# A change to a kernel

A Trainium2 kernel in raw Bass. Each change is traced through the code before it is run; then its result is given, and at the end why.

## The inputs

From the reference program:

~~~python
kernel_name = 'mk_flamingo_gated_d2_seqx_r8_c8ef26'
~~~

The reference program's inputs, by name, type and shape:

~~~text
x: float32 [64, 64, 128]
ctx_2048: float32 [64, 64, 256]
mask_BxS2_if0: int32 [64, 64]
g_xattn: float32 [2]
g_ffn: float32 [2]
L0_xattn_w_qkv: float32 [384, 128]
L0_xattn_w_proj: float32 [128, 128]
L0_xattn_b_proj: float32 [128]
L0_ffn_gate_w: float32 [128, 8]
L0_ffn_sh_gate: float32 [128, 256]
L0_ffn_sh_up: float32 [128, 256]
L0_ffn_sh_down: float32 [256, 128]
L0_ffn_rt_gate: float32 [8, 128, 256]
L0_ffn_rt_up: float32 [8, 128, 256]
L0_ffn_rt_down: float32 [8, 256, 128]
L1_xattn_W_in: float32 [128, 128]
L1_xattn_b_in: float32 [128]
L1_xattn_g_res: float32 [128]
L1_xattn_g_init: float32 [256]
L1_ffn_router_w: float32 [8, 128]
L1_ffn_router_b: float32 [8]
L1_ffn_expert_w: float32 [8, 128, 128]
L1_ffn_expert_b: float32 [8, 128]
~~~

## The kernel

This version passes the check below. Parts that the changes do not touch are left out, as marked.

~~~python
from contextlib import ExitStack
import numpy as np
import concourse.bass as bass
from concourse import mybir
F32 = mybir.dt.float32
F16 = mybir.dt.float16
BF16 = mybir.dt.bfloat16
I32 = mybir.dt.int32
U32 = mybir.dt.uint32
ALU = mybir.AluOpType
ACT = mybir.ActivationFunctionType
AX = mybir.AxisListType
ds = bass.ds
P = 128
CREDIT = 2
TURN = 4
EPS = 1e-5
class Tile:
    def __init__(self, n, turn=None, unroll=TURN):
        self.n, self.turn = n, turn
        self.t = n if turn is None else n + unroll * turn
        self.pair = n // 2 if turn is None else n // 2 + unroll // 2 * turn
        self.quad = n // 4 if turn is None else n // 4 + turn
        self.par, self.slot = n % 2, n % 4
    def cols(self, width):
        return ds(self.t * width, width)
    def done(self, per_tile=1, event=0):
        return (self.t + CREDIT) * per_tile + event + 1
    def freed(self, per_tile=1, event=0, back=None):
        back = CREDIT * per_tile if back is None else back
        return (self.t + CREDIT) * per_tile + event + 1 - back
    def quad_done(self, per_quad=1, event=0):
        return (self.quad + 1) * per_quad + event + 1
# ... lines 34 to 41 stand in the diff
        if lead:
            lead(s)
        peeled(s)
        if early:
            early(s)
    if before_loop:
        before_loop()
    with eng.Fori(0, (tiles - first) // unroll) as turn:
        for k in range(unroll):
            step(lambda lag: Tile(first + k - lag, turn, unroll))
    for s in range(tiles, tiles + depth):
        peeled(s)
        if drain:
            drain(s - tiles)
def walk_flat(tiles, depth, step):
    for s in range(tiles + depth):
        step(lambda lag: Tile(s - lag) if 0 <= s - lag < tiles else None)
def flamingo_gated_two_layers(nc, x, ctx_k, ctx_v_swapped, consts, gates, w_qkv, w_proj, b_proj, gate_w,
                              sh_gate_up, sh_down, rt_gate_up, rt_down, patch_mask, w_in, b_in, g_res, g_init,
                              router_w, router_b, expert_w, expert_b, out):
    NT = x.shape[1] // P
    D = P
    H, HD = 16, 8
    HG, G = 4, 4
    SEQ = 64
    E = 8
# ... lines 68 to 73 stand in the diff
    EARLY = NC // 2
    LAGS = 6
    REGION = NT * P + P
    SPARE = NS - NT
    DW = D + 1
    AHEAD = 3
    with ExitStack() as ctx:
        def sb(name, shape, dt=F32):
            return ctx.enter_context(nc.sbuf_tensor(name, shape, dt))
        def sem(name):
            return ctx.enter_context(nc.semaphore(name))
        X = sb("X", [P, NT * D])
        CK = sb("CK", [P, NT * D])
        CV = sb("CV", [P, NT * D])
        VALL = sb("VALL", [P, NT * DW])
        CW = [P, P, P, P, E, E, NS, 1, SEQ, TURN * E, HG]
        CO = [sum(CW[:i]) for i in range(len(CW))]
        cst = sb("cst", [P, sum(CW)])
        identf, upper, ones, decay, exp_no, exp_no8, tile_start, patch_no, place_no, regions, in_group = (
            cst[:, o:o + w] for o, w in zip(CO, CW))
        ident16 = sb("ident16", [P, P], F16)
        halfneg = sb("halfneg", [P, 1])
        epsc = sb("epsc", [P, 1])
        gate = sb("gate", [P, 4])
        tgate = sb("tgate", [P, 4])
        wqkv = sb("wqkv", [P, 3 * D])
        wproj = sb("wproj", [P, D])
        bproj = sb("bproj", [P, D])
        st = sb("st", [P, 2, 6])
        mv = sb("mv", [P, 2, 2])
# ... lines 104 to 135 left out
        before = sb("before", [P, 1, E], BF16)
# ... lines 137 to 146 left out
        tcmp = spare[:, 512:512 + NS * E].rearrange("p (s e) -> p s e", e=E)
        tjump = spare[:, 832:832 + NS * E].rearrange("p (s e) -> p s e", e=E)
        texpf = sb("texpf", [P, NS])
        texp = sb("texp", [P, NS // 4], I32)
        rowf = sb("rowf", [P, NS])
        rows_of = sb("rows_of", [P, NS], I32)
# ... lines 153 to 184 left out
        minus = sb("minus", [P, 2])
        halves = sb("halves", [P, 2])
        ve2 = sb("ve2", [P, 2])
        xr = sb("xr", [P, 2, D])
        xrT = sb("xrT", [P, 2, P])
        str_ = sb("str_", [P, 2, 6])
        rstdr = sb("rstdr", [P, NT])
        mv2 = sb("mv2", [P, 2, 2])
        xnT4 = sb("xnT4", [P, 4, P])
        hn, hnT = on, onT
        hp = sg
        dp = pexp[:, 0:2, :]
        late_sg = spare[:, 512:512 + 2 * 512].rearrange("p (i t) -> p i t", i=2)
        def shared_act(c, i):
            return pexp[:, 2 * (c % 2) + i, :] if c < EARLY else pexp[:, 2 + i, :]
        def shared_sg(c, i):
            return sg[:, i, :] if c < EARLY else late_sg[:, i, :]
        def gate_bank(c, i):
            return 2 * i if c < EARLY else 4
        def down_bank(c):
            return 4 + c % 2 if c < EARLY else 6
        pick = zeros[:, 0:2 * CT * P].rearrange("p (s t) -> p s t", s=2)
        plug = XNT[:, 0:NT * SEQ]
        DP = CV
        rbs = sb("rbs", [P, E], BF16)
        mx8 = sb("mx8", [P, 2, 8])
        ix8 = sb("ix8", [P, 2, 8], U32)
        picked = sb("picked", [P, 2, 2, E], F16)
        mask1 = sb("mask1", [P, 2, 3 * 32], F16)
        mask1T = sb("mask1T", [3 * 32, 2, P], BF16)
# ... lines 215 to 221 stand in the diff
            pitch = (H + 1) * 32
            flat = stack[:, par].rearrange("p w h c -> p (w h c)")[:, w * pitch:]
            if w == 2:
                return flat[:, 0:H * 32].rearrange("p (h c) -> p h c", c=32)[:, :, col:col + width]
            rows = flat[:, col:col + 2 * (pitch + step)].rearrange("p (w x) -> p w x", w=2)
            return rows[:, :, 0:H * 32].rearrange("p w (h c) -> p w h c", c=32)[:, :, :, 0:width]
        def twice_over(src):
            return src.unsqueeze(2).to_broadcast([P, H, 2, HD])
        def own_half(slot):
            return ktp[:, slot].rearrange("p (b x) -> p b x", b=2)[:, :, 0:G * P].rearrange("p b (g t) -> p b g t", g=G)[:, :, :, 0:SEQ]
        def ctx_half(slot):
            skewed = ktp[:, slot, SEQ:SEQ + 2 * 7 * SEQ].rearrange("p (b k t) -> p b k t", b=2, t=SEQ)
            return skewed[:, :, 0:7:2, :]
        def by_seq(bank):
            return bank.rearrange("p (g b t) -> p b g t", g=G, b=2)
        def bank16(b):
            return PS[:, b, :].bitcast(F16)
        TILE_CHUNKS = [(0, 2), (2, 8), (8, NT)]
        x_in = [sem(f"x_in{c}") for c in range(3)]
        ck_in = [sem(f"ck_in{c}") for c in range(3)]
        cv_in = [sem(f"cv_in{c}") for c in range(3)]
        consts_in = sem("consts_in")
        weights_in = sem("weights_in")
        weights_ready = sem("weights_ready")
        pool_consts = sem("pool_consts")
        gates_ready = sem("gates_ready")
        names = ("stats moments normed var_eps rstd_ready bias_added hi_ready v_kept lo_ready "
                 "ctx_hi v_half ctx_stacked xnT_done qkv_done xnT_kept qk_turned ctx_turned q_kept q_spread "
                 "k_kept ctx_kept scored maxed max_turned max_kept scored_t exped v_spread averaged "
                 "o_kept o_turned recip_ready o_normed on_turned on_kept projected x_updated")
        S = {n: sem("a_" + n) for n in names.split()}
# ... lines 253 to 280 left out
        stored = [sem(f"stored{c}") for c in range(4)]
# ... lines 282 to 297 left out
        def arrived(eng, sems, tile):
            if tile is not None and tile.turn is None:
                for c, (lo, _) in enumerate(TILE_CHUNKS):
# ... lines 301 to 310 left out
        def _(sp):
            sp.dma_start(X[:, 0:2 * D], x[:, 0:2 * D]).then_inc(x_in[0], 16)
            sp.dma_start(cst[:], consts).then_inc(consts_in, 16)
            sp.dma_start(CK[:, 0:2 * D], ctx_k[:, 0:2 * D]).then_inc(ck_in[0], 16)
            sp.dma_start(wqkv[:], w_qkv).then_inc(weights_in, 16)
            sp.dma_start(gate[:], gates).then_inc(consts_in, 16)
            sp.dma_start(pm_i[:], patch_mask).then_inc(mask_in, 16)
            sp.dma_start(wproj[:], w_proj).then_inc(weights_in, 16)
            sp.dma_start(bproj[:], b_proj).then_inc(weights_in, 16)
            sp.dma_start(gatew[:], gate_w).then_inc(weights_in, 16)
            for c in range(3):
                lo, hi = TILE_CHUNKS[c]
                if c:
                    sp.dma_start(X[:, lo * D:hi * D], x[:, lo * D:hi * D]).then_inc(x_in[c], 16)
                    sp.dma_start(CK[:, lo * D:hi * D], ctx_k[:, lo * D:hi * D]).then_inc(ck_in[c], 16)
                sp.dma_start(CV[:, lo * D:hi * D], ctx_v_swapped[:, lo * D:hi * D]).then_inc(cv_in[c], 16)
            for dst, src in ((shgu, sh_gate_up),):
                sp.dma_start(dst[:], src).then_inc(more_in, 16)
            def step(stage):
                a = stage(3)
                if a:
                    sp.wait_ge(S["max_kept"], a.done())
                    for hg in range(HG):
                        sp.dma_start(qbd[32 * hg + 24:32 * hg + 25, a.slot, :, hg, :],
                                     mT[HG * hg:HG * hg + G, a.par, :]).then_inc(shift_placed[a.par], 16)
            walk(sp, NT, LAGS, step)
            sp.wait_ge(tails_known, 1)
            for e in range(E):
                tail = sp.value_load(cnti[0:1, 0, e:e + 1], min_val=0, max_val=ROWS - P)
                sp.dma_start(sorted_x[ds(tail, P)], zeros[:, 0:DW]).then_inc(tails_zero, 16)
            sp.wait_ge(rows_known, 1)
            sp.wait_ge(spare_zero, 16)
            sp.wait_ge(tails_zero, 16 * E)
            sp.wait_ge(scattered, 16 * NT)
            def load_and_store(stage):
                l, d = stage(0), stage(7)
                if l:
                    if not (l.turn is None and l.n < 4):
                        sp.wait_ge(S["e_acted"], l.freed(back=4))
                    row = sp.value_load(rows_of[0:1, ds(l.t, 1)], min_val=0, max_val=ROWS - P)
                    sp.dma_start(xs[:, l.slot, :], sorted_x[ds(row, P)]).then_inc(xs_in[l.slot], 16)
# ... lines 352 to 358 stand in the diff
                    sp.wait_ge(S["l_out_ready"], o.done())
                    sp.dma_start(out[:, o.cols(D)], X[:, o.cols(D)]).then_inc(out_done, 16)
            walk(sp, NT, 12, store_out)
            sp.wait_ge(out_done, 16 * NT)
        @block.gpsimd
        def _(pool):
            credit(pool, ("rstd_ready", 1), ("var_eps", 1), ("bias_added", 1), ("v_spread", 1),
                   ("v_half", 1), ("r_copied", 1), ("r_var_eps", 1),
                   ("r_kept", 1))
            quad_credit(pool, ("k_score", 1), ("k_summed", 3))
            credit(pool, *((n, 1) for n in "l_x2 l_vars l_roots l_means l_shifts l_added".split()))
            pool.memset(halfneg[:], -0.5)
            pool.memset(epsc[:], EPS)
            pool.memset(two_eps[:, 0:1], EPS * EPS / (1 + EPS))
            pool.memset(two_eps[:, 1:2], EPS)
            pool.memset(minus[:], -1.0)
            pool.memset(halves[:], -0.5)
            pool.memset(b1[:], 0.0)
            pool.memset(stack[:], 0.0)
            pool.memset(vp[:], 1.0).then_inc(pool_consts, 1)
            pool.wait_ge(pool_consts, 1)
            pool.memset(stack[:, :, 1:3, 0:H, 24:25], 1.0)
            pool.memset(zeros[:], 0.0).then_inc(pool_consts, 1)
            pool.wait_ge(pool_consts, 2)
            late_loads = ((shd, sh_down), (rdn, rt_down), (w1, expert_w), (winT, w_in), (gres, g_res),
                          (rw1, router_w), (rb1, router_b), *((b1[32 * k:32 * k + E], expert_b) for k in range(3)),
                          *((ginit4[:, q * D:q * D + D], g_init) for q in range(CT)),
                          *((binB4[:, q * D:q * D + D], b_in) for q in range(CT)), (rgu, rt_gate_up))
            def step(stage):
                l, f, a, m, c, k, e, o = (stage(i) for i in (0, 1, 4, 7, 9, 13, 14, 16))
# ... lines 389 to 396 left out
                if a:
# ... lines 398 to 402 left out
                    for half in range(2):
                        if half:
# ... lines 405 to 407 left out
                        rows = slice(64 * half, 64 * half + 64)
                        pool.tensor_copy(vp[rows, a.par, half, :, 0:HD],
                                         XN2[rows, a.t, 0:D].rearrange("p (h d) -> p h d", h=H))
                        pool.tensor_copy(vp[rows, a.par, 1 - half, :, 0:HD],
                                         CV[rows, a.cols(D)].rearrange("p (h d) -> p h d", h=H))\
                            .then_inc(S["v_spread" if half else "v_half"], 1)
# ... lines 414 to 421 left out
                if f:
                    pool.wait_ge(S["normed"], f.done())
                    if f.turn is None and f.n == 0:
# ... lines 425 to 449 left out
                    for dst, src in late_loads[2 * l.n - 4:2 * l.n - 2]:
                        pool.dma_start(dst[:], src).then_inc(late_in, 16)
                    if l.n == 2:
                        pool.dma_start(sorted_x[E * REGION:ROWS].rearrange("(p r) d -> p (r d)", p=P), zeros[:])\
                            .then_inc(spare_zero, 16)
            walk_flat(NT, 16, step)
            pool.wait_ge(plug_step, 2)
            pool.dma_start(plugs, pm[:, 3, :]).then_inc(plug_out, 16)
            pool.wait_ge(plug_out, 16)
            pool.wait_ge(S["h_lifted"], Tile(EARLY - 1).done(2, 1))
            for q in range(PAIRS):
                rows = slice(SEQ * q, SEQ * q + SEQ)
                pool.dma_start(plug[rows].rearrange("p (t s) -> p t s", t=NT),
                               plugs.rearrange("(t q) s -> q t s", q=PAIRS)[q:q + 1].to_broadcast([SEQ, NT, SEQ]))\
                    .then_inc(plug_in, 16)
            pool.wait_ge(sq_summed, 2 * NC + 2)
            for q in range(PAIRS):
                pool.dma_start(ssv[SEQ * q:SEQ * q + SEQ, 1, :], ssv[SEQ * (1 - q):SEQ * (2 - q), 0, :])\
                    .then_inc(swap_in, 16)
            pool.wait_ge(swap_in, 32)
            pool.tensor_tensor(crms[:], ssk[:], ssv[:, 1, :], ALU.add).then_inc(crms_step, 1)
            pool.wait_ge(crms_step, 1)
            pool.tensor_scalar(crms[:], crms[:], 0.5 / D, EPS, ALU.mult, ALU.add).then_inc(crms_step, 1)
            pool.wait_ge(crms_step, 2)
            for part in (slice(0, 2 * CT), slice(2 * CT, NT)):
                columns = part.stop - part.start
                pool.tensor_tensor(crms[:, part], crms[:, part], halfneg[:].to_broadcast([P, columns]), ALU.pow)\
                    .then_inc(crms_step, 1)
            def gather(t):
                pool.indirect_dma_start(out=XN2[:, t, 0:D], out_offset=None, in_=sorted_y,
# ... lines 480 to 487 stand in the diff
                x, v, f, a = (stage(i) for i in (0, 2, 4, 6))
                if x:
                    if x.t + AHEAD < NT:
                        gather(x.t + AHEAD)
                    if x.slot == 0:
                        pool.wait_ge(S["h_added"], Tile(x.quad).done())
                    pool.wait_ge(y_in[x.slot], 16 * (x.quad + 1))
                    pool.tensor_tensor(X[:, x.cols(D)], X[:, x.cols(D)], XN2[:, x.t, 0:D], ALU.add)\
                        .then_inc(S["l_x2"], 1)
                if v or a:
                    turn = v.done() if v else a.done() + 4
                    both = slice(0 if v else 1, 2 if a else 1)
                    par = (v or a).par
                    if v:
                        pool.wait_ge(S["l_moments"], v.done())
                        pool.wait_ge(S["l_hn_ready"], v.freed())
                    if a:
                        pool.wait_ge(S["l_moments2"], a.done())
                        pool.wait_ge(S["l_normed"], a.freed())
                    pool.tensor_tensor(vv[:, par, both], mm[:, par, both, 1], two_eps[:, both], ALU.add)\
                        .then_inc(S["l_vars"], 1)
                    pool.tensor_tensor(nm[:, par, both], mm[:, par, both, 0], minus[:, both], ALU.mult)\
                        .then_inc(S["l_means"], 1)
                    pool.wait_ge(S["l_vars"], turn)
                    pool.tensor_tensor(roots[:, par, both], vv[:, par, both], halves[:, both], ALU.pow)\
                        .then_inc(S["l_roots"], 1)
                    pool.wait_ge(S["l_means"], turn)
                    pool.wait_ge(S["l_roots"], turn)
                    pool.tensor_tensor(shifts[:, par, both], nm[:, par, both], roots[:, par, both], ALU.mult)\
                        .then_inc(S["l_shifts"], 1)
                if f:
                    pool.wait_ge(S["l_hn_ready"], f.done())
                    if f.slot == 0:
                        pool.wait_ge(S["c_put"], Tile(f.quad).done())
# ... lines 522 to 525 left out
        def _(act):
# ... lines 527 to 544 left out
            def step(stage):
# ... lines 546 to 567 left out
                if w:
                    if not (w.turn is None and w.n < 2):
# ... lines 570 to 589 left out
                if l:
                    if l.turn is None and l.n == 0:
# ... lines 592 to 601 left out
            def shared_gate(c, i):
                act.wait_ge(S["h_lifted"], Tile(c).done(2, i))
                act.wait_ge(S["h_acted"], Tile(c).freed(2, i, back=2))
# ... lines 605 to 607 left out
            def gates_in_drain(k):
                if k == 5:
                    act.wait_ge(S["o_turned"], Tile(NT - 1).done())
                    shared_gate(0, 0)
                elif k == 6:
                    shared_gate(0, 1)
                    shared_gate(1, 0)
                elif k == 7:
                    shared_gate(1, 1)
                    act.wait_ge(late_in, 16 * 19)
                    scaled_by_gate(rdn[:, 0:512], 2)
                elif k == 8:
                    shared_gate(2, 0)
                    scaled_by_gate(rdn[:, 512:1024], 2)
                elif k == 9:
                    shared_gate(2, 1)
                    scaled_by_gate(rdn[:, 1024:1536], 2)
                elif k == 10:
                    shared_gate(3, 0)
                    scaled_by_gate(rdn[:, 1536:2048], 2)
                elif k == 11:
                    shared_gate(3, 1)
            walk(act, NT, 12, step, lambda: act.wait_ge(ck_in[2], 16), drain=gates_in_drain)
            act.wait_ge(S["h_acted"], Tile(EARLY - 1).done(2, 1))
            def sorted_step(stage):
                l, f, s, a = stage(0), stage(2), stage(3), stage(4)
                if s:
                    act.wait_ge(S["e_acted"], s.freed())
                    act.wait_ge(S["e_lifted"], s.done())
                    nc.scalar.activation(sg[:, s.par, 0:FF], PS[:, 2 + s.par, 0:FF], ACT.Silu,
                                         scale=xs[:, s.slot, D:DW]).then_inc(S["e_gated"], 1)
                if f:
                    act.wait_ge(S["e_lifted"], f.freed())
                    act.wait_ge(S["e_turned"], f.done())
                    nc.scalar.copy(xsT[:, f.par, :], PS[:, f.par, 0:P]).then_inc(S["e_turned_kept"], 1)
                if a:
# ... lines 644 to 663 stand in the diff
                for q in range(CT):
                    t = CT * c + q
                    last = nc.scalar.activation(hp[:, l.par, q * D:q * D + D], CK[:, t * D:t * D + D], ACT.Copy,
                                                scale=crms[:, t:t + 1])
                last.then_inc(S["c_hp_ready"], 1)
            def filling(s):
                if s + 1 < NC:
                    patches(s + 1)
                if s < NC:
                    shared_gate(EARLY + s // 2, s % 2)
            patches(0)
            def last_step(stage):
                l, f, n, b, m = (stage(i) for i in (3, 4, 7, 8, 10))
                if l:
                    act.wait_ge(S["l_hnT_done"], l.freed())
                    act.wait_ge(S["l_shifts"], l.done())
                    nc.scalar.activation(hn[:, l.par, :], X[:, l.cols(D)], ACT.Identity,
                                         bias=shifts[:, l.par, 0:1], scale=roots[:, l.par, 0:1]).then_inc(S["l_hn_ready"], 1)
                if n:
                    act.wait_ge(S["l_xnT_done"], n.freed())
                    act.wait_ge(S["l_shifts"], n.done() + 4)
                    nc.scalar.activation(xn[:, n.par, :], X[:, n.cols(D)], ACT.Identity, bias=shifts[:, n.par, 1:2],
                                         scale=roots[:, n.par, 1:2]).then_inc(S["l_normed"], 1)
                if f:
                    act.wait_ge(S["l_mixed"], f.freed())
                    act.wait_ge(S["l_hnT_done"], f.done())
                    nc.scalar.copy(hnT[:, f.par, :], PS[:, 0, 0:P]).then_inc(S["l_hnT_kept"], 1)
                if b:
                    if not (b.turn is None and b.n < 2):
                        act.wait_ge(S["l_masked"], b.freed(back=4))
# ... lines 694 to 699 left out
            walk(act, NT, 12, last_step, early=filling)
        @block.vector
        def _(dve):
# ... lines 703 to 706 left out
            credit(dve, ("h_acted", 2), ("h_added", 1), ("e_acted", 1), ("e_kept", 1),
# ... lines 708 to 763 left out
            def step(stage):
# ... lines 765 to 781 left out
                if l and l.turn is None and l.n == 6:
# ... lines 783 to 835 left out
            def shared_product(c, i):
                if i == 0:
                    dve.wait_ge(S["h_down"], Tile(c).freed(back=2 if c < EARLY else 1))
                dve.wait_ge(S["h_gated"], Tile(c).done(2, i))
                dve.tensor_tensor(shared_act(c, i), PS[:, gate_bank(c, i) + 1, :], shared_sg(c, i), ALU.mult)\
                    .then_inc(S["h_acted"], 1)
            def shared_add(c):
                dve.wait_ge(S["h_down"], Tile(c).done())
                xc = X[:, c * CT * D:(c + 1) * CT * D]
                dve.tensor_tensor(xc, PS[:, down_bank(c), :], xc, ALU.add).then_inc(S["h_added"], 1)
            def products_in_drain(k):
# ... lines 847 to 849 left out
                elif k == 5:
                    dve.wait_ge(S["averaged"], Tile(NT - 1).done(4, 3))
                    shared_product(0, 0)
                elif k == 6:
                    shared_product(0, 1)
                elif k == 7:
# ... lines 856 to 858 left out
                elif k == 8:
                    shared_product(2, 0)
                elif k == 9:
                    shared_product(2, 1)
                    shared_add(1)
                elif k == 10:
                    shared_product(3, 0)
                elif k == 11:
                    shared_product(3, 1)
                    shared_add(2)
            walk(dve, NT, 13, step, lambda: dve.wait_ge(x_in[2], 16), drain=products_in_drain)
# ... lines 870 to 883 left out
            then(dve.tensor_tensor(tcmp[:], tile_start.unsqueeze(2).to_broadcast([P, NS, E]),
                                   cnt[:, 2, :].unsqueeze(1).to_broadcast([P, NS, E]), ALU.is_ge))
            then(dve.tensor_tensor(tjump[:], tcmp[:], cnt[:, 3, :].unsqueeze(1).to_broadcast([P, NS, E]), ALU.mult))
# ... lines 887 to 908 left out
                    .then_inc(ends_here, 1)
            def any_of_half(w, seen):
                dve.wait_ge(ends_here, seen)
                into = pcmp[:, :, 0:w] if w > 1 else pm[:, 1, :].unsqueeze(2)
                dve.tensor_tensor(into, pcmp[:, :, 0:w], pcmp[:, :, w:2 * w], ALU.max).then_inc(ends_here, 1)
            def boundaries():
                dve.wait_ge(ends_here, 10)
                dve.tensor_tensor_scan(pm[:, 2, :], onesf[0:SEQ, 0:SEQ], pm[:, 1, :], -1.0, ALU.mult, ALU.add)\
                    .then_inc(plug_step, 1)
                dve.wait_ge(plug_step, 1)
                dve.tensor_scalar(pm[:, 3, :], pm[:, 2, :], 0.0, float(SEQ - 1), ALU.max, ALU.min).then_inc(plug_step, 1)
            def split_router_bias():
                dve.memset(rbs[:], 0.0).then_inc(bias_ready, 1)
                dve.tensor_scalar(rb1[:], rb1[:], 1.0 / 32, None, ALU.mult).then_inc(bias_ready, 1)
                dve.wait_ge(bias_ready, 2)
                dve.tensor_copy(rbs[0:32], rb1[0:32]).then_inc(bias_ready, 1)
                for rows, had in ((slice(32, 64), 3), (slice(64, 96), 6)):
                    dve.tensor_copy(rbs[rows], rb1[rows]).then_inc(bias_ready, 1)
                    dve.wait_ge(bias_ready, had + 1)
                    dve.tensor_tensor(rb1[rows], rb1[rows], rbs[rows], ALU.subtract).then_inc(bias_ready, 1)
                    dve.wait_ge(bias_ready, had + 2)
                    dve.tensor_copy(rbs[rows], rb1[rows]).then_inc(bias_ready, 1)
                rows = slice(64, 96)
                dve.wait_ge(bias_ready, 9)
                dve.tensor_tensor(rb1[rows], rb1[rows], rbs[rows], ALU.subtract).then_inc(bias_ready, 1)
                dve.wait_ge(bias_ready, 10)
                dve.tensor_copy(rbs[rows], rb1[rows]).then_inc(bias_ready, 1)
            def plugs_early(s):
                if s < 4:
                    all_pairs(s)
# ... lines 939 to 953 stand in the diff
                    dve.tensor_copy(b1s[:], b1[:]).then_inc(bias_ready, 1)
                    dve.tensor_scalar(winT[:], winT[:], gres[:], tgate[:, 1:2], ALU.mult, ALU.mult)\
                        .then_inc(bias_ready, 1)
                    mid, low = slice(32, 64), slice(64, 96)
                    dve.wait_ge(bias_ready, 15)
                    dve.tensor_tensor(b1[:], b1[:], b1s[:], ALU.subtract).then_inc(bias_ready, 1)
                    dve.wait_ge(bias_ready, 16)
                    dve.tensor_copy(b1s[mid], b1[mid]).then_inc(bias_ready, 1)
                    dve.tensor_copy(b1s[low], b1[low]).then_inc(bias_ready, 1)
                    dve.wait_ge(bias_ready, 18)
                    dve.tensor_tensor(b1[low], b1[low], b1s[low], ALU.subtract).then_inc(bias_ready, 1)
                    dve.wait_ge(bias_ready, 19)
                    dve.tensor_copy(b1s[low], b1[low]).then_inc(bias_ready, 1)
            def sorted_step(stage):
                l, s, d = stage(0), stage(3), stage(6)
                if d:
                    dve.wait_ge(S["e_down"], d.done())
                    if not (d.turn is None and d.n < 4):
                        dve.wait_ge(stored[d.slot], 16 * d.quad)
                    dve.tensor_copy(YS[:, d.slot, :], PS[:, 6 + d.par, 0:D]).then_inc(S["e_kept"], 1)
                if s:
                    dve.wait_ge(S["e_act_turned"], s.freed())
                    dve.wait_ge(S["e_gated"], s.done())
# ... lines 977 to 989 stand in the diff
                    dve.wait_ge(plug_in, 32)
                    dve.wait_ge(spare_zero, 16)
                    dve.wait_ge(tails_zero, 16 * E)
                dve.wait_ge(S["c_placed"], l.freed())
                for q in range(PAIRS):
                    rows = slice(SEQ * q, SEQ * q + SEQ)
                    last = dve.tensor_scalar(
                        pick[rows, l.par, :].rearrange("p (t s) -> p t s", t=CT)[:, :, SEQ * q:SEQ * q + SEQ],
                        plug[rows, c * CT * SEQ:(c + 1) * CT * SEQ].rearrange("p (t s) -> p t s", t=CT),
                        patch_no[rows], None, ALU.is_equal)
                last.then_inc(S["c_picked"], 1)
            def depooled(c):
# ... lines 1002 to 1008 stand in the diff
            def put_down(c):
                dve.wait_ge(S["c_placed"], Tile(c).done())
                dve.tensor_tensor(DP[:, c * CT * D:(c + 1) * CT * D], PS[:, 3, :], binB4[:], ALU.add)\
# ... lines 1012 to 1018 stand in the diff
                if s < NC:
                    depooled(s)
                    pick_plugs(s)
                if s % 2 == 0 and 2 <= s <= NC:
                    shared_add(EARLY + s // 2 - 1)
            def last_step(stage):
                w, a, r, m, o = (stage(i) for i in (1, 6, 9, 10, 12))
                if w:
                    dve.wait_ge(S["l_x2"], w.done())
                    dve.bn_stats(st[:, w.par, :], X[:, w.cols(D)]).then_inc(S["l_stats"], 1)
                if a:
                    dve.wait_ge(S["l_added"], a.done())
                    dve.wait_ge(S["l_mixed"], a.done())
                    dve.tensor_tensor(X[:, a.cols(D)], PS[:, 1, 0:D], X[:, a.cols(D)], ALU.add).then_inc(S["l_x3"], 1)
                if w:
                    dve.wait_ge(S["l_shifts"], w.freed())
                    dve.wait_ge(S["l_stats"], w.done())
                    dve.nop(nofuse=True)
                    dve.bn_aggr(mm[:, w.par, 0, :], st[:, w.par, :]).then_inc(S["l_moments"], 1)
                if a:
                    dve.wait_ge(S["l_x3"], a.done())
                    dve.nop(nofuse=True)
                    dve.bn_stats(str_[:, a.par, :], X[:, a.cols(D)]).then_inc(S["l_stats2"], 1)
                if r:
                    dve.wait_ge(S["l_routed"], r.done())
                    dve.nop(nofuse=True)
                    dve.max(mx8[:, r.par, :], PS[:, 3, 0:E]).then_inc(S["l_choice"], 1)
                if a:
                    dve.wait_ge(S["l_shifts"], a.freed() + 4)
# ... lines 1048 to 1078 left out
            walk(dve, NT, 12, last_step, early=filling)
        @block.tensor
        def _(pe):
# ... lines 1082 to 1085 left out
            credit(pe, *((n, 1) for n in ("h_down e_turned e_act_turned e_lifted e_down c_depooled c_placed l_hnT_done "
# ... lines 1087 to 1129 left out
            def shared_lift(c, i):
                if (c, i) == (0, 0):
                    pe.wait_ge(more_in, 16)
                    pe.wait_ge(S["maxed"], Tile(NT - 1).done(4, 3))
                    pe.wait_ge(S["exped"], Tile(NT - 1).done(4, 3))
                pe.wait_ge(S["r_xnT_kept"], Tile(CT * c + CT - 1).done())
                back = 2 if c < EARLY else 1
                pe.wait_ge(S["h_acted"], Tile(c).freed(2, i, back=back))
# ... lines 1138 to 1142 left out
            def shared_down(c):
                if c == 0:
                    pe.wait_ge(shd_ready, 1)
                    pe.wait_ge(S["v_kept"], Tile(NT - 1).done())
                    pe.wait_ge(S["lo_ready"], Tile(NT - 1).done())
                if c == 1:
                    pe.wait_ge(S["o_normed"], Tile(NT - 1).done())
                pe.wait_ge(S["h_acted"], Tile(c).done(2, 1))
                pe.wait_ge(S["h_added"], Tile(c).freed(back=2 if c < EARLY else 1))
# ... lines 1152 to 1157 left out
            def shared_in_drain(k):
# ... lines 1159 to 1161 left out
                elif k == 6:
                    shared_down(0)
                    shared_lift(1, 1)
                elif k == 7:
                    shared_lift(2, 0)
                    shared_down(1)
                elif k == 8:
                    shared_lift(2, 1)
                elif k == 9:
                    shared_lift(3, 0)
                elif k == 10:
                    shared_down(2)
                    shared_lift(3, 1)
                elif k == 12:
# ... lines 1176 to 1183 left out
            def step(stage):
# ... lines 1185 to 1210 left out
                if m and m.turn is None and m.n == NT - 1:
                    shared_lift(1, 0)
                if ro and ro.turn is None and ro.n == NT - 1:
# ... lines 1214 to 1283 left out
            walk(pe, NT, 13, step, drain=shared_in_drain)
# ... lines 1285 to 1288 left out
            pe.wait_ge(S["h_added"], Tile(EARLY - 1).done())
            def sorted_step(stage):
                f, s, a, b = (stage(i) for i in range(2, 6))
                if s:
                    e_lift = pe.snap(expert_of[s.slot], min_val=0, max_val=E - 1)
                    pe.wait_ge(S["e_acted"], s.freed())
                    pe.wait_ge(S["e_turned_kept"], s.done())
                    nc.tensor.matmul(PS[:, 2 + s.par, :], xsT[:, s.par, :], rgu[:, ds(e_lift * (2 * FF), 2 * FF)],
                                     start=True, stop=True).then_inc(S["e_lifted"], 1)
                if f:
                    pe.wait_ge(S["e_turned_kept"], f.freed())
                    pe.wait_ge(xs_in[f.slot], 16 * (f.quad + 1))
                    nc.tensor.transpose(PS[:, f.par, 0:P], xs[:, f.slot, 0:D], identf).then_inc(S["e_turned"], 1)
                if b:
                    e_down = pe.snap(expert_of[b.slot], min_val=0, max_val=E - 1)
                    pe.wait_ge(S["e_kept"], b.freed())
                    pe.wait_ge(S["e_act_kept"], b.done())
                    for i in range(2):
                        last = nc.tensor.matmul(PS[:, 6 + b.par, 0:D], act2T[:, b.par, i * P:i * P + P],
                                                rdn[:, ds(e_down * FF + i * D, D)], start=(i == 0), stop=(i == 1))
                    last.then_inc(S["e_down"], 1)
                if f:
                    if f.slot == 0:
                        pe.reg_mov(four_experts, pe.value_load(texp[0:1, ds(f.quad, 1)],
                                                               min_val=0, max_val=E ** 4 - 1))
                    four = pe.snap(four_experts, min_val=0, max_val=E ** 4 - 1)
                    pe.reg_mov(expert_of[f.slot], four // E ** f.slot % E)
                if a:
                    pe.wait_ge(S["e_act_kept"], a.freed())
                    pe.wait_ge(S["e_acted"], a.done())
                    for i in range(2):
# ... lines 1320 to 1327 stand in the diff
                pe.wait_ge(S["c_hp_ready"], f.done())
                nc.tensor.matmul(PS[:, 7, :], decay, hp[:, f.par, :], start=True, stop=True).then_inc(S["c_depooled"], 1)
            def place_patches(c):
                l = Tile(c)
                pe.wait_ge(S["c_put"], l.freed(back=1))
                pe.wait_ge(S["c_dp_kept"], l.done())
                pe.wait_ge(S["c_picked"], l.done())
                for q in range(CT):
                    at = slice(q * P, q * P + P)
                    last = nc.tensor.matmul(PS[:, 3, at], pick[:, l.par, at], dp[:, l.par, at], start=True, stop=True)
                last.then_inc(S["c_placed"], 1)
            def filling(s):
                if 1 <= s <= NC:
                    place_patches(s - 1)
                if s < NC:
                    depool(s)
                if s % 2 == 0 and 2 <= s <= NC:
                    shared_down(EARLY + s // 2 - 1)
                if s < NC:
                    shared_lift(EARLY + s // 2, s % 2)
                if s == NC + 1:
                    pe.wait_ge(S["c_put"], Tile(NC - 1).done())
                    pe.wait_ge(S["h_added"], Tile(NC - 1).done())
            pe.wait_ge(bias_ready, 20)
            pe.wait_ge(late_ready, 8)
            def last_step(stage):
                f, s, b, r, m, y = (stage(i) for i in (4, 5, 8, 9, 10, 11))
                if r:
                    pe.wait_ge(S["l_choice"], r.freed(4, 1, back=4))
                    pe.wait_ge(S["l_xnT_kept"], r.done())
# ... lines 1358 to 1397 left out
            walk(pe, NT, 12, last_step, lead=filling)
# ... lines 1399 to 1411 left out
def kernel(**inputs):
# ... lines 1413 to 1449 left out
    args = [nc.dram_tensor(k, v.shape, _mybir.dt.from_np(v.dtype), kind="ExternalInput").ap() for k, v in arrays.items()]
    args.append(nc.dram_tensor("out_dram", (128, nt * 128), _mybir.dt.float32, kind="ExternalOutput").ap())
# ... lines 1452 to 1454 left out
~~~

## The check

Each version is built for the chip and then run in the instruction-level simulator with its race detector on. The run must end, and the outputs must be finite and agree with the reference within bounds. A version can fail by a data race, a semaphore race, a deadlock, NaN or inf, wrong values, a read of memory that it has not written, or a refusal by the build. The simulator fills memory that was never written with NaN and refuses most reads of bytes that still belong to an earlier tile.

## Change 1, to the kernel above

~~~diff
--- before.py
+++ after.py
@@ -34,8 +34,8 @@
     def quad_freed(self, per_quad=1, event=0):
         return self.quad * per_quad + event + 1
 def walk(eng, tiles, depth, step, before_loop=None, unroll=TURN, lead=None, early=None, drain=None):
-    first = -(-depth // unroll) * unroll
-    assert tiles % unroll == 0 and tiles > first
+    first = depth + (tiles - depth) % unroll
+    assert tiles > first
     def peeled(s):
         step(lambda lag: Tile(s - lag) if 0 <= s - lag < tiles else None)
     for s in range(first):
@@ -68,6 +68,7 @@
     FF = 256
     PAIRS = P // SEQ
     NS = (NT * P + E * (P - 1)) // P
+    STEPS = NS
     NS += -NS % TURN
     CT = 4
     NC = NT // CT
@@ -215,7 +216,7 @@
         z = vp.rearrange("p s b h c -> p s (b h c)").rearrange("p s (e t) -> p s e t", e=E)
         ROWS = E * REGION + SPARE * P
         sorted_x = nc.dram_tensor("sorted_x", (ROWS, DW), F32).ap()
-        sorted_y = nc.dram_tensor("sorted_y", (NS * P, D), F32).ap()
+        sorted_y = nc.dram_tensor("sorted_y", (STEPS * P, D), F32).ap()
         plugs = nc.dram_tensor("plugs", (NT * PAIRS, SEQ), F32).ap()
         PS = ctx.enter_context(nc.psum_tensor("PS", [P, 8, 512], F32))
         def parts(par, w, col, step, width):
@@ -352,7 +353,7 @@
                 if d:
                     sp.wait_ge(S["e_kept"], d.done())
                     sp.dma_start(sorted_y[ds(d.t * P, P)], YS[:, d.slot, :]).then_inc(stored[d.slot], 16)
-            walk(sp, NS, 7, load_and_store)
+            walk(sp, STEPS, 7, load_and_store)
             def store_out(stage):
                 o = stage(12)
                 if o:
@@ -480,8 +481,8 @@
                                         in_offset=bass.IndirectOffsetOnAxis(ap=places[:, t:t + 1], axis=0))\
                     .then_inc(y_in[t % 4], 16)
             pool.wait_ge(places_known, 1)
-            for done in stored:
-                pool.wait_ge(done, 16 * (NS // 4))
+            for k, done in enumerate(stored):
+                pool.wait_ge(done, 16 * len(range(k, STEPS, 4)))
             for t in range(AHEAD):
                 gather(t)
             def last_step(stage):
@@ -644,20 +645,20 @@
                     act.wait_ge(S["e_down"], a.freed())
                     act.wait_ge(S["e_act_turned"], a.done())
                     nc.scalar.copy(act2T[:, a.par, :], PS[:, 4 + a.par, 0:FF]).then_inc(S["e_act_kept"], 1)
-                if l and l.turn is not None and l.par == 0:
-                    half = l.slot // 2
+                if l and l.turn is not None and l.par == 1:
+                    half = 1 if l.slot == 1 else 0
                     act.wait_ge(sq_summed, 2 * l.turn + half + 1)
                     nc.scalar.activation(squares[:, 2 * half + 1, :], (CK, CV)[half][:, ds(l.turn * (CT * D), CT * D)], ACT.Square)\
                         .then_inc(squared, 1)
             def gated_early(s):
                 if s < 4:
                     scaled_by_gate(*((ginit4[:], 1), (binB4[:], 1), (w1[:, 0:512], 3), (w1[:, 512:1024], 3))[s])
-            walk(act, NS, 7, sorted_step, early=gated_early)
+            walk(act, STEPS, 7, sorted_step, early=gated_early)
             def patches(c):
                 l = Tile(c)
                 if c == 0:
                     act.wait_ge(crms_step, 3)
-                    act.wait_ge(S["e_acted"], Tile(NS - 1).done())
+                    act.wait_ge(S["e_acted"], Tile(STEPS - 1).done())
                 if c == 2:
                     act.wait_ge(crms_step, 4)
                 act.wait_ge(S["c_depooled"], l.freed())
@@ -939,15 +940,14 @@
                 elif s == 4:
                     any_of_half(32, 4)
                     any_of_half(16, 5)
+                    any_of_half(8, 6)
                 elif s == 5:
-                    any_of_half(8, 6)
                     any_of_half(4, 7)
                     any_of_half(2, 8)
                     any_of_half(1, 9)
+                    boundaries()
                 elif s == 6:
-                    boundaries()
                     split_router_bias()
-                elif s == 7:
                     dve.tensor_scalar(b1[:], b1[:], tgate[0:3 * 32, 3:4], None, ALU.mult).then_inc(bias_ready, 1)
                     dve.tensor_scalar(gres[:], gres[:], (1 + EPS) ** -0.5, None, ALU.mult).then_inc(bias_ready, 1)
                     dve.wait_ge(bias_ready, 13)
@@ -977,13 +977,13 @@
                     dve.scalar_tensor_tensor(out=hact[:, s.par, 0, 0:FF], in0=PS[:, 2 + s.par, FF:2 * FF],
                                              scalar=xs[:, s.slot, D:DW], in1=sg[:, s.par, 0:FF],
                                              op0=ALU.mult, op1=ALU.mult).then_inc(S["e_acted"], 1)
-                if l and l.turn is not None and l.par == 1:
+                if l and l.turn is not None and l.par == 0:
                     half = l.slot // 2
                     dve.wait_ge(squared, 2 * l.turn + half + 1)
                     into = ssk[:, ds(l.turn * CT, CT)] if half == 0 else ssv[:, 0, ds(l.turn * CT, CT)]
                     dve.tensor_reduce(into, squares[:, 2 * half + 1, :].rearrange("p (t d) -> p t d", t=CT), AX.X, ALU.add)\
                         .then_inc(sq_summed, 1)
-            walk(dve, NS, 7, sorted_step, early=plugs_early)
+            walk(dve, STEPS, 7, sorted_step, early=plugs_early)
             def pick_plugs(c):
                 l = Tile(c)
                 if c == 0:
@@ -1002,7 +1002,7 @@
                 f = Tile(c)
                 if c == 0:
                     dve.wait_ge(late_ready, 6)
-                    dve.wait_ge(S["e_act_turned"], Tile(NS - 1).done())
+                    dve.wait_ge(S["e_act_turned"], Tile(STEPS - 1).done())
                 dve.wait_ge(S["c_placed"], f.freed())
                 dve.wait_ge(S["c_depooled"], f.done())
                 dve.tensor_tensor(dp[:, f.par, :], PS[:, 7, :], ginit4[:], ALU.mult).then_inc(S["c_dp_kept"], 1)
@@ -1012,7 +1012,7 @@
                     .then_inc(S["c_put"], 1)
             def filling(s):
                 if s == 0:
-                    dve.wait_ge(S["e_down"], Tile(NS - 1).done())
+                    dve.wait_ge(S["e_down"], Tile(STEPS - 1).done())
                 if 1 <= s <= NC:
                     shared_product(EARLY + (s - 1) // 2, (s - 1) % 2)
                     put_down(s - 1)
@@ -1320,8 +1320,8 @@
                         last = nc.tensor.transpose(PS[:, 4 + a.par, i * P:i * P + P],
                                                    hact[:, a.par, 0, i * P:i * P + P], identf)
                     last.then_inc(S["e_act_turned"], 1)
-            walk(pe, NS, 7, sorted_step)
-            pe.wait_ge(S["e_kept"], Tile(NS - 1).done())
+            walk(pe, STEPS, 7, sorted_step)
+            pe.wait_ge(S["e_kept"], Tile(STEPS - 1).done())
             def depool(c):
                 f = Tile(c)
                 pe.wait_ge(S["c_dp_kept"], f.freed(back=1))
~~~

### Trace

1. Hunks in order.
- `walk`: `first` becomes `depth + (tiles - depth) % unroll`; touches every walk.
- `STEPS` holds the unrounded `NS`; `sorted_y` shrinks to `STEPS * P` rows.
- SP, ACT, DVE and PE sorted walks run `STEPS` tiles; Pool waits on `stored[k]` per slot.
- ACT squares move to odd tiles with a new `half`; touches `squares`, `sq_summed`, `squared`.
- Waits on `e_acted`, `e_act_turned`, `e_down`, `e_kept` use `Tile(STEPS - 1)`.
- `plugs_early` packs s = 4..7 into 4..6; touches `ends_here`, `plug_step`, `bias_ready`.
- DVE reduces move to even tiles; touch `ssk`, `ssv`.

2. Sizes. `tcmp` spans `512:512 + NS * E` and `tjump` starts at 832; 320 / 8 gives NS = 40 if the two abut. With NT = 32: (4096 + 1016) // 128 = 39, rounded to 40. So STEPS = 39, NC = 8, EARLY = 4. The old walk had first = 8 and 8 turns; the new one has first = 7 + 32 % 4 = 7 and (39 − 7) // 4 = 8 turns. The loop covers tiles 7..38.

3. Other walks over NT = 32. Depth 12: 12 + 20 % 4 = 12, unchanged. Depth 13: 13 + 19 % 4 = 16, unchanged. Depth 6 (`LAGS`): 6 + 26 % 4 = 8, unchanged. Only the sorted walks shift.

4. `Tile` in the shifted loop. Stage tiles have n = 7 + k − lag, at least 0 for lag 7. `t = n + 4 * turn`, `quad = n // 4 + turn`, `slot = n % 4`: these equal t // 4 and t % 4 for any n. For `l`, k = 0..3 gives n = 7, 8, 9, 10, slots 3, 0, 1, 2, parities 1, 0, 1, 0. The guards `not (l.turn is None and l.n < 4)`: `d` at lag 6 now enters the loop with t = 1, 2, 3 on DVE and waits `stored[d.slot] >= 16 * d.quad` = 0, which holds at once. `l` at lag 0 with n < 4 stays peeled. On PE, `four_experts` is loaded when `f.slot == 0`; f = tile 5, 6, 7 in turn 0 use the value loaded for tile 4 at peeled step 6, held in the register. `texp` has NS // 4 = 10 entries and quad reaches 9. Indices are consistent.

5. `stored`. Tiles 0..38 give slots 0, 1, 2 ten stores and slot 3 nine; `len(range(k, 39, 4))` is 10, 10, 10, 9. The waits 160, 160, 160, 144 match. `sorted_y` holds 39 × 128 rows; the padded total cannot exceed 5112 // 128 = 39 tiles, so `places` stays inside. `rows_of` keeps 40 entries, read to 38. `Tile(38).done()` = 41 equals credit 2 plus 39 increments.

6. Squares order. ACT: k = 0 (slot 3) gives half 0, k = 2 (slot 1) gives half 1. DVE: k = 1 (slot 0) gives `0 // 2` = 0, k = 3 (slot 2) gives 1. This is the same k pattern as before: ACT at k = 0, 2 and DVE at k = 1, 3. ACT waits `sq_summed >= 2 * turn + half + 1`; Pool's `2 * NC + 2` = 18 equals 16 reduces plus a credit of 2. Turn 0 half 0 waits 1; turn 1 half 0 waits 3, the first reduce of half 0, which frees `squares[:, 1]`. Turn 7 half 1 waits 16, reduce number 14, the turn-6 half-1 read. Eight turns give 16 reduces, and columns `turn * 512` cover 4096. Counts hold.

7. Does the first Square come too early? It moves from step 8 to step 7 on ACT, after the waits of that step: `e_acted >= s.freed()` for s = tile 4, value 5, meaning tile 2 acted (formerly tile 3). `squares` is defined in left-out lines and may alias another buffer; `spare` holds `tcmp`, and `pcmp` may alias too. Those lines are left out. What the printed lines give: DVE runs `early(s)` after `peeled(s)`. Tile 2 acts at DVE step 5, after `early(0..4)`. Previously tile 3 acted at step 6, after `early(5)`, which held the last `pcmp` use, `any_of_half(1, 9)`.

8. That shift needs a closer look. `any_of_half` at s = 5 now runs widths 4, 2, 1 after `peeled(5)`, so after tile 2's `e_acted`. ACT's step 7 also waits `e_turned`, `e_down >= a.freed()` (a = tile 3, so tile 1 down) and `e_act_turned >= a.done()` for tile 3. PE's transpose for tile 3 waits `e_acted >= a.done()`, tile 3 acted. That product is issued at DVE step 6, after `early(5)`, whose `any_of_half(1, 9)` completion is waited by `dve.wait_ge(ends_here, 10)` in `boundaries()` before it. So the first Square follows every `pcmp` access. In the old code the same chain gave tile 4, after `early(6)`, which held `boundaries` (`pm`, `onesf`) and `split_router_bias`. The new code moves `boundaries` into s = 5, covered as shown: its scan is waited through `plug_step >= 1`. `split_router_bias` works on `rbs` (own tensor) and `rb1` (a loaded weight), no longer ordered before the first Square; `squares` aliasing them is not suggested by any printed line.

9. `plugs_early` counts. `ends_here` waits run 4, 5, 6 then 7, 8, 9, 10 in the same order. `bias_ready`: `split_router_bias` ends at 11, `b1` and `gres` give 13, `wait_ge(bias_ready, 13)`, then up to 20, met by PE's wait of 20. With first = 7, `early` runs for s = 0..6, so s == 6 is reached. ACT's `gated_early` uses s < 4.

10. Gated operands at s = 6. The `b1` scaling and `winT` product move one step earlier on DVE. They read `b1`, `gres`, `winT`, loaded by `late_loads` on `late_in`, and `tgate`. `split_router_bias` already ran at s = 6 and reads `rb1` from the same `late_in` without its own wait, so a wait on `late_in` precedes it in left-out lines; ACT's constant `16 * 19` exceeds the count 7 + 3 + 4 + 4 + 1 = 19 loads exactly by zero, so only the full count is a sound wait and it covers `b1`, `gres`, `winT`. New neighbours: `tensor_copy(rbs[rows], ...)` then `tensor_scalar(b1...)` touch different tensors, and both SBUF inputs of each two-input op start on the same rows. Increments 11 to 13 come from one engine, and the wait is for the full 13.

11. Deadlock? DVE k = 1 waits `squared`, from ACT k = 0, which depends on tile 3 acted (DVE step 6): earlier. ACT k = 2 waits a reduce from the prior turn. SP loads tile l after `e_acted` of l − 4 (lag 3, an earlier step). SP's store of tile 0 now sits in turn 0 at step 7, waiting `e_kept` from DVE step 6. No cycle appears. The drain runs s = 39..45, lag 7 reaching tile 38.

12. Dropped tile 39. It held only padding; `sorted_x` spare rows remain zeroed with `SPARE = NS - NT`, unchanged. The gather's source `sorted_y` is now fully written, 39 tiles.

13. Weighing. Counts, slots and parities agree across the four shifted walks. The riskiest new access is the first ACT Square into `squares` one step earlier; it is closed by `act.wait_ge(S["e_act_turned"], a.done())`, which chains through tile 3's `e_acted` behind the repacked s = 5 work. The version is forecast to pass.

Verdict before the run: it passes the check (chance of passing: 80 in 100).

### Result

The version passed the check. It also gave the right result on a Trainium2 chip.

## Why change 1 passed

A near version deadlocked:

~~~text
DeadlockException: Deadlock detected!
simulate(): machine quiescent with 6 timeline(s) still parked — deadlock:
  Core 0: DVE waits for ACT, ACT waits for PE, PE waits for DVE.
  The program has branches, so an instruction said to be still to come may never run.
  Core 0: DVE is stuck at I-10266 (FusedRegOps, just before kernel.py:984): squared (Sem212) is 1 and must be >= 2. ACT I-3240 (Activation, kernel.py:651) adds 1 on each pass of its loop, and ACT is stuck in that loop at I-3251; 1 more instruction would add to it.
[cut]
~~~

From that version to this one:

~~~diff
--- before.py
+++ after.py
@@ -217,5 +217,5 @@
         ROWS = E * REGION + SPARE * P
         sorted_x = nc.dram_tensor("sorted_x", (ROWS, DW), F32).ap()
-        sorted_y = nc.dram_tensor("sorted_y", (NS * P, D), F32).ap()
+        sorted_y = nc.dram_tensor("sorted_y", (STEPS * P, D), F32).ap()
         plugs = nc.dram_tensor("plugs", (NT * PAIRS, SEQ), F32).ap()
         PS = ctx.enter_context(nc.psum_tensor("PS", [P, 8, 512], F32))
@@ -646,6 +646,6 @@
                     act.wait_ge(S["e_act_turned"], a.done())
                     nc.scalar.copy(act2T[:, a.par, :], PS[:, 4 + a.par, 0:FF]).then_inc(S["e_act_kept"], 1)
-                if l and l.turn is not None and l.par == 0:
-                    half = l.slot // 2
+                if l and l.turn is not None and l.par == 1:
+                    half = 1 if l.slot == 1 else 0
                     act.wait_ge(sq_summed, 2 * l.turn + half + 1)
                     nc.scalar.activation(squares[:, 2 * half + 1, :], (CK, CV)[half][:, ds(l.turn * (CT * D), CT * D)], ACT.Square)\
@@ -978,5 +978,5 @@
                                              scalar=xs[:, s.slot, D:DW], in1=sg[:, s.par, 0:FF],
                                              op0=ALU.mult, op1=ALU.mult).then_inc(S["e_acted"], 1)
-                if l and l.turn is not None and l.par == 1:
+                if l and l.turn is not None and l.par == 0:
                     half = l.slot // 2
                     dve.wait_ge(squared, 2 * l.turn + half + 1)
~~~

The rule comes from the code. `par` and `slot` are `n % 2` and `n % 4`, so work keyed on them inside a `Fori` moves when `first` moves by anything but a multiple of 4.

With 39 tiles and depth 7, `first` is 7. The loop's tiles are n = 7, 8, 9, 10, with slots 3, 0, 1, 2.

The near version kept the old guards. DVE reduced on `l.par == 1`, so at k = 0 it took `half = l.slot // 2` = 1 and waited for `squared >= 2`. ACT squared on `l.par == 0`, at k = 1 and k = 3. Its k = 1 Square gave 1, matching the message: "squared (Sem212) is 1 and must be >= 2".

The second Square lay behind ACT's k = 2 step, likely `e_act_turned` for tile 5. PE likely stopped before that transpose, on `e_kept` for tile 2, which DVE raises only in step 8. That closes the printed cycle: DVE, ACT, PE, DVE. In the original kernel `first` = 8 protected the same guards, because k = 0 had slot 0.

This version swaps the guards. ACT squares at k = 0 and 2, and `half = 1 if l.slot == 1 else 0` gives halves 0, 1. DVE reduces at k = 1 and 3 and waits for 1, then 2, each raised one step earlier.

The trace in hindsight. Step 6 decided it, using the slots and parities from step 4.

Step 13 ranked the earlier Square as the riskiest access. The near run shows the parity pairing of step 6 is where this change could break.

Several steps rested on guesses or left-out lines. Step 2 inferred NS = 40 from the `tcmp` and `tjump` offsets and took NT = 32; the near message, a wait for 2 at DVE's first reduce, fits `first` = 7. Steps 7 and 8 could not see what `squares` aliases. Step 10 assumed a `late_in` wait. The pass with the race detector on settles the last two doubts for the checker.

To carry over. When a change moves the number of peeled steps before a hardware loop, list `n`, `par` and `slot` for each unrolled position. Then check that every producer and consumer keyed on them still runs producer first, with the wait values matching in turn 0.
